# Sigmoid-gated normalised graph propagation with residual and layer norm

A Trainium2 kernel in raw Bass, and a series of changes to it. Each change is traced through the code, then its result is given.

For each of eight batches the kernel symmetrises the 2048 by 2048 adjacency in ten tile steps of four rows: the tensor engine transposes blocks into four `tw` banks, the vector engine adds them to `K` and multiplies by the sigmoid gate held in `A`. The finished lower rows are transposed again through two `kt` banks, and the scalar engine copies them to the mirrored tiles while summing degrees. The vector and GpSimd engines turn degrees into `d` and `z`, and the tensor engine accumulates the products in `yp`; scaling, residual and layer norm follow one and two batches later. Each compute engine runs its own program over 40 rows per batch, with lags placing the later stages. Counting semaphores such as `tw_done`, `sum_done`, `lower_done`, `kt_done` and `upper_done` order every buffer between engines.

## The reference

~~~python
import numpy as np
import jax
import jax.numpy as jnp
def _softmax(x, axis=-1):
    return jax.nn.softmax(x, axis=axis)
def _gelu(x):
    return jax.nn.gelu(x, approximate=True)
def _silu(x):
    return jax.nn.silu(x)
def _sigmoid(x):
    return jax.nn.sigmoid(x)
def _layernorm(x, axis=-1, eps=1e-05):
    m = jnp.mean(x, axis=axis, keepdims=True)
    v = jnp.var(x, axis=axis, keepdims=True)
    return (x - m) / jnp.sqrt(v + eps)
def _scatter_add(tgt, idx, src, axis=0):
    return tgt.at[idx].add(src)
def _segment_sum(src, seg, n):
    return jax.ops.segment_sum(src, seg, n)
kernel_name = 'mk_adj_resnorm_d1_adj_r2_8ff179'
def setup_inputs(seed: int=0):
    np.random.seed(seed)
    _w = jnp.asarray
    def _rec_inputs():
        import jax
        import jax.numpy as jnp
        _gk = jax.random.key(seed)
        x = -0.000929 + 1 * jax.random.normal(jax.random.fold_in(_gk, 1), (8, 2048, 64), jnp.float32)
        _w = (1.0 + jnp.arange(2048, dtype=jnp.float32)) ** (-0.5)
        _w = _w / _w.mean()
        _pij = jnp.clip(0.00390625 * _w[:, None] * _w[None, :], 0.0, 1.0)
        _a = jax.random.uniform(jax.random.fold_in(_gk, 2), (8, 2048, 2048)) < _pij
        _a = jnp.logical_or(_a, jnp.eye(2048, dtype=bool))
        _af = _a.astype(jnp.float32)
        _af = _af * jax.random.uniform(jax.random.fold_in(_gk, 3), (8, 2048, 2048), jnp.float32, 0.05, 1)
        adj = _af
        return (x, adj)
    x, adj = _rec_inputs()
    def _L0_gnn_setup():
        import jax, jax.numpy as jnp
        import numpy as np
        B, N, C, R = (4, 2048, 64, 16)
        EPS = 1e-12
        key = jax.random.key(seed)
        k_x, k_w, k_u = jax.random.split(key, 3)
        x = jax.random.normal(k_x, (B, N, C), dtype=jnp.float32)
        W = jax.random.uniform(k_w, (B, N, N), dtype=jnp.float32)
        U = 0.01 * jax.random.normal(k_u, (N, R), dtype=jnp.float32)
        w_scale = jnp.asarray(1.0, dtype=jnp.float32)
        return {'x': x, 'W': W, 'U': U, 'w_scale': w_scale}
    _L0_gnn_all = _L0_gnn_setup()
    _L0_gnn_in = {k: v for k, v in _L0_gnn_all.items() if k in ('U', 'w_scale')}
    del _L0_gnn_all
    return {'x': x, 'adj': adj, 'L0_gnn_U': _L0_gnn_in['U'], 'L0_gnn_w_scale': _L0_gnn_in['w_scale']}
def reference(x, adj, L0_gnn_U, L0_gnn_w_scale):
    import jax
    import jax.numpy as jnp
    def _L0_gnn_ref(x, W, U, w_scale):
        import jax, jax.numpy as jnp
        import numpy as np
        B, N, C, R = (4, 2048, 64, 16)
        EPS = 1e-12
        Ws = 0.5 * (W + jnp.swapaxes(W, -1, -2))
        A = jax.nn.sigmoid(U @ U.T)
        K = Ws * A[None, :, :]
        deg = jnp.maximum(K.sum(axis=-1), EPS)
        d = jax.lax.rsqrt(deg)
        K = K * d[:, :, None] * d[:, None, :]
        return w_scale * jnp.einsum('bnm,bmc->bnc', K, x)
    x = _layernorm(x + _L0_gnn_ref(x, adj, L0_gnn_U, L0_gnn_w_scale), axis=-1)
    return x
_drawn_inputs = setup_inputs
def setup_inputs(seed=0):
    import zlib
    import numpy as np
    out = dict(_drawn_inputs(seed))
    spreads = {}
    factors = {'L0_gnn_U': 64.0}
    for name, (base, spread) in spreads.items():
        noise = np.random.default_rng([zlib.crc32(name.encode()), seed]).standard_normal(out[name].shape)
        drawn = base * np.exp(spread * noise) if base else spread * noise
        out[name] = jnp.asarray(drawn.astype(out[name].dtype))
    for name, factor in factors.items():
        out[name] = (out[name] * factor).astype(out[name].dtype)
    return out
~~~

## The kernel

This version passes the check below.

~~~python
from contextlib import ExitStack
import numpy as np
import concourse.bass as bass
from concourse import mybir
ALU = mybir.AluOpType
ACT = mybir.ActivationFunctionType
F32 = mybir.dt.float32
F32R = mybir.dt.float32r
AX_X = mybir.AxisListType.X
P = 128
G = 4
UW = G * P
DEG_EPS = 1e-12
LN_EPS = 1e-5
STEPS = [(0, 0), (1, 0), (1, 1), (2, 0), (3, 0), (2, 1), (3, 1), (3, 2), (2, 2), (3, 3)]
FIRST_LOADS = [u for i, j in STEPS for u in (((j, i), (i, j)) if i != j else ((i, j),))]
Z_GROUPS = [(0, G, 4), (G, 2 * G, 6), (2 * G, 3 * G, 8), (3 * G, 4 * G, 9)]
NZ = len(Z_GROUPS)
PAIRS = [((0, 0), (0, 1)), ((0, 2), (0, 3)), ((1, 0), (1, 1)), ((1, 2), (1, 3)),
         ((2, 0), (2, 1)), ((3, 0), (3, 1)), ((2, 2), (2, 3)), ((3, 2), (3, 3))]
PAIR_OF = {u: q for q, pair in enumerate(PAIRS) for u in pair}
Z_OF_PAIR = {0: 0, 2: 1, 4: 2, 5: 3}
LAST_PAIR_OF_Z = [1, 3, 6, 7]
LAST_PAIR_OF_BANK = [5, 7]
LOADS = [(0, 1), (0, 0)] + [u for pair in PAIRS[1:] for u in pair]
def lower_width(step, r):
    i, j = STEPS[step]
    return UW if i != j else P * (r + 1)
def upper_rows(step):
    return G if STEPS[step][0] != STEPS[step][1] else G - 1
LOWER = [(s, r) for s in range(len(STEPS)) for r in range(G)]
UPPER = [(s, r) for s in range(len(STEPS)) for r in range(upper_rows(s))]
NL, NU, NQ = len(LOWER), len(UPPER), len(PAIRS)
TW_RING, KT_RING = 4, 2
UPPERS_TO = [sum(upper_rows(t) for t in range(s + 1)) for s in range(len(STEPS))]
A_AT = [sum(lower_width(*g) for g in LOWER[:n]) for n in range(NL + 1)]
UPPER_LAG = 2
PRODUCT_ROWS = [29, 29, 31, 31, 37, 37, 37, 37, 41, 41, 41, 41, 45, 45, 45, 45, 45, 45, 48, 48, 48, 48, 48, 48, 53, 53, 57, 57, 62, 62, 62, 64]
DEG_ROWS = [25, 34, 40, 43]
Z_ROWS = [26, 37, 43, 45]
KEEP_ROW = 61
SCALE_ROW = 51
COPY_ROWS = [58, 65]
Y_ROWS = [64, 67]
Y_SCALE_ROWS = [64, 67]
ADD_ROWS = [71, 72, 73, 74]
MEAN_ROW = 76
CENTER_ROWS = [76, 77, 78, 79]
SQUARE_ROW = 80
VAR_ROW = 82
DIVIDE_ROWS = [86, 87, 88, 89]
STORE_PAIR = 6
LN_PARTS = 4
X_AFTER = 9
GATES = 3
OWN = sum(row < NL for row in PRODUCT_ROWS[G - 1::G])
def upper_row_of(s, r):
    return (s + 1) * G + r + UPPER_LAG
def gates_before(row):
    return min(NL, 1 + GATES * row // 2) if row else 0
def due(row, lag, clock):
    return clock == NL * lag + row
LAST_PAIRS = [n for n in PAIRS[OWN:] if n[0][1] == 0] + [n for n in PAIRS[OWN:] if n[0][1] != 0]
LAST_BANK0 = sum(n[0][1] == 0 for n in PAIRS[OWN:])
LAST_Y_CHUNK = 2
def kernel_body(nc, x, adj, u, w_scale, out):
    B, N, C = x.shape
    R = u.shape[1]
    NC = N // P
    NU_SIDE = N // UW
    assert N == NU_SIDE * UW and 2 * C == P and 4 * R <= P and NU_SIDE == 4
    with ExitStack() as ctx:
        def sb(name, shape, dt=F32, scope=ctx):
            return scope.enter_context(nc.sbuf_tensor(name, shape, dt))
        def sem(name):
            return ctx.enter_context(nc.semaphore(name))
        with ExitStack() as early:
            ut_a = sb("ut_a", [P, N], F32R, early)
            ut_b = sb("ut_b", [P, N], F32R, early)
            stack_a = sb("stack_a", [P, NC, P], F32, early)
            stack_b = sb("stack_b", [P, NC, P], F32, early)
        place = [(2, 2), (3, 3), (3, 2), (2, 3)]
        place += [n for n in FIRST_LOADS if n not in place]
        K = {n: sb(f"k_{n[0]}{n[1]}", [P, G, UW]) for n in place}
        A = sb("gate", [P, A_AT[NL]])
        xt = sb("xt", [P, NC, C])
        x_keep = sb("x_keep", [P, NC, C])
        z = sb("z", [P, NC, C])
        h = sb("h", [P, NC, C])
        y_sb = sb("y_sb", [P, 2, UW])
        ident = sb("ident", [P, P])
        deg_parts = sb("deg_parts", [P, NC, 5])
        deg = sb("deg", [P, NC])
        d = sb("d", [P, NC])
        f = sb("f", [P, NC])
        minus_half = sb("minus_half", [P, NC])
        mean = sb("mean", [P, NC])
        var = sb("var", [P, NC])
        rstd = sb("rstd", [P, NC])
        ws = sb("ws", [P, 1])
        u_sb = h[:, :, :].rearrange("p n c -> p (n c)")[:, 0:NC * R].rearrange("p (n r) -> p n r", n=NC)
        tw = ctx.enter_context(nc.psum_tensor("tw", [P, TW_RING, UW], F32))
        kt = ctx.enter_context(nc.psum_tensor("kt", [P, KT_RING, UW], F32))
        yp = ctx.enter_context(nc.psum_tensor("yp", [P, 2, UW], F32))
        tw_bank = [g % TW_RING for g in range(NL)]
        assert NL % TW_RING == 0 and NU % KT_RING == 0
        def h_last(k):
            return K[(1, 0)][:, k, :].rearrange("p (n c) -> p n c", c=C)
        loaded = {n: sem(f"loaded_{n[0]}{n[1]}") for n in LOADS}
        h_moved, ws_loaded, x_loaded = sem("h_moved"), sem("ws_loaded"), sem("x_loaded")
        x_kept = sem("x_kept")
        const_ready, ident_ready = sem("const_ready"), sem("ident_ready")
        high_ready, stack_ready = sem("high_ready"), sem("stack_ready")
        ut_done, ut_copied = sem("ut_done"), sem("ut_copied")
        uu_done, gate_ready = sem("uu_done"), sem("gate_ready")
        tw_done, sum_done, lower_done = sem("tw_done"), sem("sum_done"), sem("lower_done")
        kt_done, upper_done = sem("kt_done"), sem("upper_done")
        deg_summed, deg_ready, d_ready, z_ready = sem("deg_summed"), sem("deg_ready"), sem("d_ready"), sem("z_ready")
        prod_done, y_copied, yt_done = sem("prod_done"), sem("y_copied"), sem("yt_done")
        f_ready, y_scaled, h_ready = sem("f_ready"), sem("y_scaled"), sem("h_ready")
        h_summed, mean_ready, centered, squared = sem("h_summed"), sem("mean_ready"), sem("centered"), sem("squared")
        sq_summed, var_ready, rstd_ready, normed = sem("sq_summed"), sem("var_ready"), sem("rstd_ready"), sem("normed")
        UT_BANKS = [(yp, 0), (yp, 1), (tw, 0), (tw, 1), (tw, 2), (tw, 3), (kt, 0), (kt, 1)]
        first_unit = {m: min(q for q, pair in enumerate(PAIRS) for n in pair if n[1] == m) for m in range(NU_SIDE)}
        last_unit = {m: max(q for q, pair in enumerate(PAIRS) for n in pair if n[1] == m) for m in range(NU_SIDE)}
        def rows_of(t, b):
            return t[b, :, :].rearrange("(n p) c -> p n c", p=P)
        def per_row(v, n0, n1):
            return v[:, n0:n1].unsqueeze(2).broadcast_to([P, n1 - n0, C])
        block = ctx.enter_context(nc.Block())
        @block.sync
        def _(sp):
            def load_unit(b, n):
                i, j = n
                src = adj[b, i * UW:(i + 1) * UW, j * UW:(j + 1) * UW].rearrange("(g p) m -> p g m", p=P)
                sp.dma_start(K[n][:, :, :], src).then_inc(loaded[n], 16)
            sp.dma_start(u_sb, u.rearrange("(n p) r -> p n r", p=P)).then_inc(h_moved, 16)
            for k, n in enumerate(FIRST_LOADS):
                if k == X_AFTER:
                    sp.dma_start(xt[:, :, :], rows_of(x, 0)).then_inc(x_loaded, 16)
                if n in ((3, 2), (2, 3)):
                    sp.wait_ge(ut_done, 8)
                if n in ((2, 2), (3, 3)):
                    sp.wait_ge(uu_done, NL)
                load_unit(0, n)
            def load_pair(b, q):
                sp.wait_ge(prod_done, b * NQ + (q + 1 - NQ))
                for n in (LOADS[0:2] if q == 0 else PAIRS[q]):
                    load_unit(b, n)
            def store(b):
                sp.wait_ge(normed, LN_PARTS * (b + 1))
                sp.dma_start(rows_of(out, b), h[:, :, :]).then_inc(h_moved, 16)
            for q in range(NQ):
                load_pair(1, q)
            with sp.Fori(2, B) as b:
                for q in range(NQ):
                    load_pair(b, q)
                    if q == STORE_PAIR:
                        store(b - 2)
            store(B - 2)
            for k in range(2):
                sp.wait_ge(normed, LN_PARTS * (B - 1) + (k + 1))
                sp.dma_start(rows_of(out, B - 1)[:, 8 * k:8 * k + 8, :], h_last(k)).then_inc(h_moved, 16)
            sp.wait_ge(h_moved, 16 * (B + 2))
        @block.gpsimd
        def _(pool):
            nc.gpsimd.memset(ident[:, :], 0.0).then_inc(const_ready, 1)
            pool.wait_ge(const_ready, 1)
            nc.gpsimd.affine_select(out=ident[:, :], in_=ident[:, :], compare_op=ALU.not_equal, fill=1.0,
                                    base=0, pattern=[[-1, P]], channel_multiplier=1).then_inc(ident_ready, 1)
            nc.gpsimd.memset(minus_half[:, :], -0.5).then_inc(const_ready, 1)
            pool.wait_ge(const_ready, 2)
            def part(k):
                return slice(k * NC // LN_PARTS, (k + 1) * NC // LN_PARTS)
            def add_x(b, k):
                if k == 0:
                    pool.wait_ge(x_kept, b + 1)
                pool.wait_ge(y_scaled, 2 * b + (2 * k // LN_PARTS + 1))
                nc.gpsimd.tensor_tensor(h[:, part(k), :], h[:, part(k), :], x_keep[:, part(k), :],
                                        ALU.add).then_inc(h_ready, 1)
            def center(b, k):
                if k == 0:
                    pool.wait_ge(mean_ready, b + 1)
                nc.gpsimd.tensor_tensor(h[:, part(k), :], h[:, part(k), :],
                                        per_row(mean, part(k).start, part(k).stop),
                                        ALU.add).then_inc(centered, 1)
            def spread(b):
                pool.wait_ge(var_ready, b + 1)
                nc.gpsimd.tensor_tensor(rstd[:, :], var[:, :], minus_half[:, :], ALU.pow).then_inc(rstd_ready, 1)
            def divide(b, k):
                if k == 0:
                    pool.wait_ge(rstd_ready, b + 1)
                nc.gpsimd.tensor_tensor(h[:, part(k), :], h[:, part(k), :],
                                        per_row(rstd, part(k).start, part(k).stop),
                                        ALU.mult).then_inc(normed, 1)
            def degrees(b, k):
                pool.wait_ge(deg_ready, NZ * b + (k + 1))
                s = slice(*Z_GROUPS[k][:2])
                nc.gpsimd.tensor_tensor(d[:, s], deg[:, s], minus_half[:, s], ALU.pow).then_inc(d_ready, 1)
            def beside_row(b, row):
                pool.wait_ge(lower_done, b * NL + row)
            def beside(b, row, lag):
                for k in range(NZ):
                    if due(row, lag, DEG_ROWS[k]):
                        degrees(b, k)
                for k in range(LN_PARTS):
                    if due(row, lag, ADD_ROWS[k]):
                        beside_row(b + lag, row)
                        add_x(b, k)
                    if due(row, lag, CENTER_ROWS[k]):
                        beside_row(b + lag, row)
                        center(b, k)
                    if due(row, lag, DIVIDE_ROWS[k]):
                        beside_row(b + lag, row)
                        divide(b, k)
                if due(row, lag, VAR_ROW):
                    spread(b)
            def steps(b, lags):
                for row in range(NL):
                    for lag in range(lags - 1, -1, -1):
                        beside(b - lag, row, lag)
            steps(0, 1)
            steps(1, 2)
            with pool.Fori(2, B) as b:
                steps(b, 3)
            for k in range(NZ):
                if DEG_ROWS[k] >= NL:
                    degrees(B - 1, k)
            for k in range(LN_PARTS):
                if ADD_ROWS[k] >= 2 * NL:
                    add_x(B - 2, k)
            for k in range(LN_PARTS):
                if CENTER_ROWS[k] >= 2 * NL:
                    center(B - 2, k)
            if VAR_ROW >= 2 * NL:
                spread(B - 2)
            for k in range(LN_PARTS):
                if DIVIDE_ROWS[k] >= 2 * NL:
                    divide(B - 2, k)
            pool.wait_ge(normed, LN_PARTS * (B - 1))
            for k in range(2):
                pool.wait_ge(var_ready, B - 1 + (k + 1))
                s = slice(8 * k, 8 * k + 8)
                nc.gpsimd.tensor_tensor(rstd[:, s], var[:, s], minus_half[:, s], ALU.pow).then_inc(rstd_ready, 1)
        @block.tensor
        def _(pe):
            def bank_free(b, g, first):
                before = [n for n in range(g) if tw_bank[n] == tw_bank[g]]
                if before:
                    pe.wait_ge(sum_done, b * NL + (before[-1] + 1))
                elif not first:
                    last = max(n for n in range(NL) if tw_bank[n] == tw_bank[g])
                    pe.wait_ge(sum_done, b * NL + (last + 1 - NL))
            def transpose_adjacency(b, s, r, first):
                i, j = STEPS[s]
                g = s * G + r
                if r == 0:
                    pe.wait_ge(loaded[(j, i)], b * 16 + 16)
                bank_free(b, g, first)
                for c in range(lower_width(s, r) // P):
                    t = pe.transpose(tw[:, tw_bank[g], c * P:(c + 1) * P], K[(j, i)][:, c, r * P:(r + 1) * P],
                                     ident[:, :])
                t.then_inc(tw_done, 1)
            def transpose_rows(b, s, r, first):
                i, j = STEPS[s]
                g = UPPER.index((s, r))
                if r == 0:
                    pe.wait_ge(lower_done, b * NL + G * (s + 1))
                if not first or g >= KT_RING:
                    pe.wait_ge(upper_done, b * NU + (g + 1 - KT_RING))
                chunks = range(G) if i != j else range(r + 1, G)
                for k, c in enumerate(chunks):
                    t = pe.transpose(kt[:, g % KT_RING, k * P:(k + 1) * P], K[(i, j)][:, c, r * P:(r + 1) * P],
                                     ident[:, :])
                t.then_inc(kt_done, 1)
            def product(b, q, c, first):
                if c == 0:
                    if q in Z_OF_PAIR:
                        pe.wait_ge(z_ready, NZ * b + (Z_OF_PAIR[q] + 1))
                    if q == 0 and first:
                        pe.wait_ge(gate_ready, NL)
                    elif q < 2 and not first:
                        pe.wait_ge(y_scaled, 2 * b + (q - 1))
                for n, m in PAIRS[q]:
                    at = (m % 2) * C
                    t = pe.matmul(yp[at:at + C, m // 2, :], z[:, n * G + c, :], K[(n, m)][:, c, :],
                                  start=(q == first_unit[m] and c == 0), stop=(q == last_unit[m] and c == G - 1))
                if c == G - 1:
                    t.then_inc(prod_done, 1)
            def transpose_last_y(k):
                pe.wait_ge(y_copied, 2 * B - 2 + (k + 1))
                if k == 0:
                    pe.wait_ge(sum_done, B * NL)
                for c in range(G):
                    t = pe.transpose(tw[:, k, c * P:(c + 1) * P], K[(0, 0)][:, k, c * P:(c + 1) * P],
                                     ident[:, :])
                t.then_inc(yt_done, 1)
            def transpose_y(b, k):
                pe.wait_ge(y_copied, 2 * b + (k + 1))
                for c in range(G):
                    t = pe.transpose(yp[:, k, c * P:(c + 1) * P], y_sb[:, k, c * P:(c + 1) * P], ident[:, :])
                t.then_inc(yt_done, 1)
            def outer_product(g):
                s, r = LOWER[g]
                i, j = STEPS[s]
                if g >= 2:
                    pe.wait_ge(gate_ready, g - 1)
                w = lower_width(s, r)
                pe.matmul(yp[:, g % 2, 0:w], ut_a[:, (i * G + r) * P:(i * G + r + 1) * P],
                          ut_b[:, j * UW:j * UW + w], start=True, stop=True).then_inc(uu_done, 1)
            def products_at(b, row, lag, first):
                for at in range(NQ * G):
                    if due(row, lag, PRODUCT_ROWS[at]):
                        product(b, at // G, at % G, first)
            def uppers_at(b, row, lag, first):
                for up in UPPER:
                    if due(row, lag, upper_row_of(*up)):
                        transpose_rows(b, *up, first)
            def steps(b, lags):
                for row in range(NL):
                    transpose_adjacency(b, *LOWER[row], lags == 1)
                    for lag in range(lags):
                        for k in range(2):
                            if due(row, lag, Y_ROWS[k]):
                                transpose_y(b - lag, k)
                    if lags == 1:
                        for g in range(gates_before(row), gates_before(row + 1)):
                            outer_product(g)
                    for lag in range(lags - 1, -1, -1):
                        products_at(b - lag, row, lag, lags - lag == 1)
                    for lag in range(lags - 1, -1, -1):
                        uppers_at(b - lag, row, lag, lags - lag == 1)
            pe.wait_ge(ident_ready, 1)
            for k, (dst, bank) in enumerate(UT_BANKS):
                if k < 2:
                    pe.wait_ge(stack_ready, k + 1)
                src = (stack_a, stack_b)[k % 2]
                for n in range(G):
                    t = pe.transpose(dst[:, bank, n * P:(n + 1) * P], src[:, G * (k // 2) + n, :], ident[:, :])
                t.then_inc(ut_done, 1)
            pe.wait_ge(ut_copied, 8)
            steps(0, 1)
            steps(1, 2)
            with pe.Fori(2, B) as b:
                steps(b, 3)
            for row in range(NL):
                uppers_at(B - 1, row, 1, False)
            for q, pair in enumerate(LAST_PAIRS):
                if pair in PAIRS and PAIRS.index(pair) in Z_OF_PAIR:
                    pe.wait_ge(z_ready, NZ * (B - 1) + (Z_OF_PAIR[PAIRS.index(pair)] + 1))
                for c in range(G):
                    if q == LAST_BANK0 and c == LAST_Y_CHUNK:
                        transpose_last_y(0)
                    for n, m in pair:
                        at = (m % 2) * C
                        t = pe.matmul(yp[at:at + C, m // 2, :], z[:, n * G + c, :], K[(n, m)][:, c, :],
                                      start=False, stop=(q in (LAST_BANK0 - 1, NQ - OWN - 1) and c == G - 1))
                t.then_inc(prod_done, 1)
            transpose_last_y(1)
        @block.scalar
        def _(act):
            def gate_row(g):
                w = lower_width(*LOWER[g])
                act.wait_ge(uu_done, g + 1)
                nc.scalar.activation(A[:, A_AT[g]:A_AT[g] + w], yp[:, g % 2, 0:w],
                                     ACT.Sigmoid).then_inc(gate_ready, 1)
            def upper_row(b, s, r):
                i, j = STEPS[s]
                g = UPPER.index((s, r))
                c0, part = (0, i) if i != j else (P * (r + 1), 4)
                n = j * G + r
                act.wait_ge(kt_done, b * NU + (g + 1))
                nc.scalar.activation(K[(j, i)][:, r, c0:UW], kt[:, g % KT_RING, 0:UW - c0], ACT.Copy,
                                     accum_out=deg_parts[:, n, part:part + 1]).then_inc(upper_done, 1)
            def copy_y(b, k, first):
                act.wait_ge(prod_done, b * NQ + (LAST_PAIR_OF_BANK[k] + 1))
                if not first:
                    act.wait_ge(sq_summed, b)
                nc.scalar.activation(y_sb[:, k, :], yp[:, k, :], ACT.Copy).then_inc(y_copied, 1)
            def square(b):
                act.wait_ge(centered, LN_PARTS * (b + 1))
                nc.scalar.activation(y_sb[:, :, :].rearrange("p k w -> p (k w)"),
                                     h[:, :, :].rearrange("p n c -> p (n c)"), ACT.Square).then_inc(squared, 1)
            def keep_x(b, first):
                act.wait_ge(x_loaded, b * 16 + 16)
                if not first:
                    act.wait_ge(h_ready, LN_PARTS * b)
                nc.scalar.activation(x_keep[:, :, :].rearrange("p n c -> p (n c)"),
                                     xt[:, :, :].rearrange("p n c -> p (n c)"), ACT.Copy).then_inc(x_kept, 1)
            def load_x(b):
                act.dma_start(xt[:, :, :], rows_of(x, b)).then_inc(x_loaded, 16)
            def uppers_at(b, row, lag):
                for up in UPPER:
                    if due(row, lag, upper_row_of(*up)):
                        upper_row(b, *up)
            def beside(b, row, lag, first):
                if due(row, lag, KEEP_ROW):
                    keep_x(b, first)
                    act.wait_ge(z_ready, NZ * (b + 1))
                    act.wait_ge(x_kept, b + 1)
                    load_x(b + 1)
                for k in range(2):
                    if due(row, lag, COPY_ROWS[k]):
                        copy_y(b, k, first)
                if due(row, lag, SQUARE_ROW):
                    square(b)
            def steps(b, lags):
                for row in range(NL):
                    if lags == 1:
                        for g in range(gates_before(row), gates_before(row + 1)):
                            gate_row(g)
                    for lag in range(lags - 1, -1, -1):
                        uppers_at(b - lag, row, lag)
                    for lag in range(lags - 1, -1, -1):
                        beside(b - lag, row, lag, lags - lag == 1)
            act.dma_start(ws[:, :], w_scale.partition_broadcast(P)).then_inc(ws_loaded, 16)
            for k in range(4):
                act.wait_ge(ut_done, 2 * k + 2)
                src, bank = UT_BANKS[2 * k + 1]
                nc.scalar.activation(ut_b[:, k * UW:(k + 1) * UW], src[:, bank, :], ACT.Copy).then_inc(ut_copied, 1)
            steps(0, 1)
            steps(1, 2)
            with act.Fori(2, B) as b:
                steps(b, 3)
            for row in range(NL):
                uppers_at(B - 1, row, 1)
            if SQUARE_ROW >= 2 * NL:
                square(B - 2)
            for k in range(2):
                act.wait_ge(prod_done, B * NQ - (len(LAST_PAIRS) - LAST_BANK0 if k == 0 else 0))
                nc.scalar.activation(K[(0, 0)][:, k, :], yp[:, k, :], ACT.Copy).then_inc(y_copied, 1)
                act.wait_ge(centered, LN_PARTS * (B - 1) + (k + 1))
                nc.scalar.activation(K[(0, 1)][:, k, :], K[(1, 0)][:, k, :], ACT.Square).then_inc(squared, 1)
        @block.vector
        def _(dve):
            def add_row(b, g):
                s, r = LOWER[g]
                w = lower_width(s, r)
                row = K[STEPS[s]][:, r, 0:w]
                if r == 0:
                    dve.wait_ge(loaded[STEPS[s]], b * 16 + 16)
                dve.wait_ge(tw_done, b * NL + (g + 1))
                nc.vector.tensor_tensor(row, tw[:, tw_bank[g], 0:w], row, ALU.add).then_inc(sum_done, 1)
            def gate_product(b, g, first):
                s, r = LOWER[g]
                i, j = STEPS[s]
                w = lower_width(s, r)
                row = K[(i, j)][:, r, 0:w]
                if first:
                    dve.wait_ge(gate_ready, g + 1)
                dve.wait_ge(sum_done, b * NL + (g + 1))
                nc.vector.tensor_tensor_reduce(row, row, A[:, A_AT[g]:A_AT[g] + w], 1.0, 0.0, ALU.mult, ALU.add,
                                               deg_parts[:, i * G + r, j:j + 1]).then_inc(lower_done, 1)
            def sum_degrees(b, k):
                n0, n1, top = Z_GROUPS[k]
                dve.wait_ge(lower_done, b * NL + G * (top + 1))
                dve.wait_ge(upper_done, b * NU + UPPERS_TO[top])
                nc.vector.tensor_reduce(deg[:, n0:n1], deg_parts[:, n0:n1, :], AX_X, ALU.add).then_inc(deg_summed, 1)
                dve.wait_ge(deg_summed, NZ * b + (k + 1))
                nc.vector.tensor_scalar(deg[:, n0:n1], deg[:, n0:n1], 0.5, DEG_EPS, ALU.mult,
                                        ALU.max).then_inc(deg_ready, 1)
            def make_z(b, k, first):
                n0, n1, _ = Z_GROUPS[k]
                dve.wait_ge(d_ready, NZ * b + (k + 1))
                dve.wait_ge(x_loaded, b * 16 + 16)
                if not first:
                    dve.wait_ge(prod_done, b * NQ + (LAST_PAIR_OF_Z[k] + 1 - NQ))
                nc.vector.tensor_tensor(z[:, n0:n1, :], xt[:, n0:n1, :], per_row(d, n0, n1),
                                        ALU.mult).then_inc(z_ready, 1)
            def scale(b):
                dve.wait_ge(d_ready, NZ * b + NZ)
                nc.vector.tensor_scalar(f[:, :], d[:, :], ws[:, 0:1], 0.5, ALU.mult, ALU.mult).then_inc(f_ready, 1)
            def scale_y(b, k):
                if k == 0:
                    dve.wait_ge(f_ready, b + 1)
                    dve.wait_ge(h_moved, b * 16 + 16)
                dve.wait_ge(yt_done, 2 * b + (k + 1))
                src = yp[:, k, :].rearrange("p (c half e) -> p half c e", c=G, half=2)
                fk = f[:, 8 * k:8 * k + 8].rearrange("p (half c) -> p half c", half=2).unsqueeze(3)
                dst = h[:, 8 * k:8 * k + 8, :].rearrange("p (half c) e -> p half c e", half=2)
                nc.vector.tensor_tensor(dst, src, fk.broadcast_to([P, 2, G, C]),
                                        ALU.mult).then_inc(y_scaled, 1)
            def row_mean(b):
                dve.wait_ge(h_ready, LN_PARTS * (b + 1))
                nc.vector.tensor_reduce(mean[:, :], h[:, :, :], AX_X, ALU.add).then_inc(h_summed, 1)
                dve.wait_ge(h_summed, b + 1)
                nc.vector.tensor_scalar(mean[:, :], mean[:, :], -1.0 / C, None, ALU.mult).then_inc(mean_ready, 1)
            def row_var(b):
                dve.wait_ge(squared, b + 1)
                nc.vector.tensor_reduce(var[:, :], y_sb[:, :, :].rearrange("p k (n c) -> p (k n) c", c=C), AX_X,
                                        ALU.add).then_inc(sq_summed, 1)
                dve.wait_ge(sq_summed, b + 1)
                nc.vector.tensor_scalar(var[:, :], var[:, :], 1.0 / C, LN_EPS, ALU.mult,
                                        ALU.add).then_inc(var_ready, 1)
            def beside(b, row, lag, first):
                for k in range(2):
                    if due(row, lag, Y_SCALE_ROWS[k]):
                        scale_y(b, k)
                if due(row, lag, MEAN_ROW):
                    row_mean(b)
                if due(row, lag, VAR_ROW):
                    row_var(b)
                for k in range(NZ):
                    if due(row, lag, DEG_ROWS[k]):
                        sum_degrees(b, k)
                    if due(row, lag, Z_ROWS[k]):
                        make_z(b, k, first)
                if due(row, lag, SCALE_ROW):
                    scale(b)
            def steps(b, lags):
                for g in range(NL):
                    add_row(b, g)
                    if g:
                        gate_product(b, g - 1, lags == 1)
                    elif lags > 1:
                        gate_product(b - 1, NL - 1, lags == 2)
                    for lag in range(lags - 1, -1, -1):
                        beside(b - lag, g, lag, lags - lag == 1)
            def finish_last(k):
                s, hk, done = slice(8 * k, 8 * k + 8), h_last(k), B - 1 + (k + 1)
                parts_done = LN_PARTS * (B - 1) + (k + 1)
                dve.wait_ge(yt_done, 2 * B - 2 + (k + 1))
                src = tw[:, k, :].rearrange("p (c half e) -> p half c e", c=G, half=2)
                fk = f[:, s].rearrange("p (half c) -> p half c", half=2).unsqueeze(3)
                nc.vector.tensor_tensor(hk.rearrange("p (half c) e -> p half c e", half=2), src,
                                        fk.broadcast_to([P, 2, G, C]), ALU.mult).then_inc(y_scaled, 1)
                dve.wait_ge(y_scaled, 2 * B - 2 + (k + 1))
                nc.vector.tensor_tensor(hk, hk, xt[:, s, :], ALU.add).then_inc(h_ready, 1)
                dve.wait_ge(h_ready, parts_done)
                if k == 0:
                    dve.wait_ge(centered, LN_PARTS * (B - 1))
                nc.vector.tensor_reduce(mean[:, s], hk, AX_X, ALU.add).then_inc(h_summed, 1)
                dve.wait_ge(h_summed, done)
                nc.vector.tensor_scalar(mean[:, s], mean[:, s], -1.0 / C, None, ALU.mult).then_inc(mean_ready, 1)
                dve.wait_ge(mean_ready, done)
                nc.vector.tensor_tensor(hk, hk, per_row(mean, 8 * k, 8 * k + 8), ALU.add).then_inc(centered, 1)
                dve.wait_ge(squared, done)
                if k == 0:
                    dve.wait_ge(rstd_ready, B - 1)
                nc.vector.tensor_reduce(var[:, s], K[(0, 1)][:, k, :].rearrange("p (n c) -> p n c", c=C), AX_X,
                                        ALU.add).then_inc(sq_summed, 1)
                dve.wait_ge(sq_summed, done)
                nc.vector.tensor_scalar(var[:, s], var[:, s], 1.0 / C, LN_EPS, ALU.mult,
                                        ALU.add).then_inc(var_ready, 1)
                dve.wait_ge(rstd_ready, done)
                nc.vector.tensor_tensor(hk, hk, per_row(rstd, 8 * k, 8 * k + 8), ALU.mult).then_inc(normed, 1)
            nc.vector.memset(deg_parts[:, :, :], 0.0)
            nc.vector.memset(stack_a[:, :, 4 * R:P], 0.0)
            nc.vector.memset(stack_b[:, :, 4 * R:P], 0.0)
            dve.wait_ge(h_moved, 16)
            for part, t in ((0, stack_a), (2, stack_a), (0, stack_b), (1, stack_b)):
                last = nc.vector.tensor_copy(t[:, :, part * R:(part + 1) * R].bitcast(F32R), u_sb)
            last.then_inc(high_ready, 1)
            dve.wait_ge(high_ready, 1)
            high = stack_a[:, :, 0:R]
            for t, parts in ((stack_a, (1, 3)), (stack_b, (2, 3))):
                for part in parts:
                    last = nc.vector.tensor_tensor(t[:, :, part * R:(part + 1) * R], u_sb, high, ALU.subtract)
                last.then_inc(stack_ready, 1)
            for k in range(4):
                dve.wait_ge(ut_done, 2 * k + 1)
                src, bank = UT_BANKS[2 * k]
                nc.vector.tensor_copy(ut_a[:, k * UW:(k + 1) * UW], src[:, bank, :]).then_inc(ut_copied, 1)
            dve.wait_ge(ws_loaded, 16)
            steps(0, 1)
            steps(1, 2)
            with dve.Fori(2, B) as b:
                steps(b, 3)
            gate_product(B - 1, NL - 1, False)
            for k in range(NZ):
                if DEG_ROWS[k] >= NL:
                    sum_degrees(B - 1, k)
                if Z_ROWS[k] >= NL:
                    make_z(B - 1, k, False)
            for k in range(2):
                if Y_SCALE_ROWS[k] >= 2 * NL:
                    scale_y(B - 2, k)
            if MEAN_ROW >= 2 * NL:
                row_mean(B - 2)
            if VAR_ROW >= 2 * NL:
                row_var(B - 2)
            scale(B - 1)
            dve.wait_ge(f_ready, B)
            for k in range(2):
                finish_last(k)
_INS = ["x", "adj", "L0_gnn_U", "L0_gnn_w_scale"]
def kernel(**inputs):
    import concourse.bacc as bacc
    from concourse.bass_utils import run_bass_kernel_spmd
    nc = bacc.Bacc("TRN2", target_bir_lowering=False, num_devices=1, dynamic_dma_scratch_size=4096)
    arrays, args = {}, []
    for name in _INS:
        a = np.ascontiguousarray(inputs[name])
        if a.ndim == 0:
            a = a.reshape(1)
        arrays[f"in_{name}_dram"] = a
        args.append(nc.dram_tensor(f"in_{name}_dram", a.shape, mybir.dt.from_np(a.dtype), kind="ExternalInput").ap())
    shape = inputs["x"].shape
    args.append(nc.dram_tensor("out_dram", shape, mybir.dt.from_np(np.dtype("float32")), kind="ExternalOutput").ap())
    kernel_body(nc, *args)
    result = run_bass_kernel_spmd(nc, [arrays], core_ids=[0])
    return result.results[0]["out_dram"]
~~~

## The check

Each version is built for the chip and then run in the instruction-level simulator with its race detector on. The run must end, and the outputs must be finite and agree with the reference within bounds. A version can fail by a data race (a PSUM bank conflict among them), a semaphore race, a deadlock, NaN or inf, wrong values, a read of memory that it has not written, or a refusal by the build. The simulator fills memory that was never written with NaN and refuses most reads of bytes that still belong to an earlier tile.

## Change 1, to the kernel above

~~~diff
--- before.py
+++ after.py
@@ -369,7 +369,7 @@
                 g = UPPER.index((s, r))
                 c0, part = (0, i) if i != j else (P * (r + 1), 4)
                 n = j * G + r
-                act.wait_ge(kt_done, b * NU + (g + 1))
+                act.wait_ge(kt_done, b * NU + (g + 1 + (r % 2 == 0 and r + 1 < upper_rows(s))))
                 nc.scalar.activation(K[(j, i)][:, r, c0:UW], kt[:, g % KT_RING, 0:UW - c0], ACT.Copy,
                                      accum_out=deg_parts[:, n, part:part + 1]).then_inc(upper_done, 1)
             def copy_y(b, k, first):
~~~

The scalar engine's `upper_row` now waits, at an even row whose step has a next row, until `kt_done` counts that next row's transposes too. Two things are to be checked: whether `transpose_rows` can fill the next `kt` bank while `upper_done` still lacks the held row, and whether no wait the tensor engine meets before that row needs a scalar instruction queued behind the held `upper_row`.

Upper rows alternate between two banks by `g % KT_RING`. For index g+1, `transpose_rows` waits on `upper_done` for b*36 + (g+2-2), which is b*36 + g. Rows 0 to g-1 supply that count, the held row g is not among them, and its bank is the other one. Row g+1 can be filled and `kt_done` reaches g+2, the count that row g awaits.

A held row has even r, so it falls on an even row 2m and its partner on 2m+1. In the first batch, up to row 25, the tensor engine meets `outer_product` 3m+2 and 3m+3 there, needing `gate_ready` 3m+2. That is `gate_row(3m+1)`, of row 2m, issued before `uppers_at`. At row 27 `transpose_y` needs the `copy_y` of row 25.

The `sum_done` wait needs vector row 2m-3. The product at row 29 needs nothing later than `make_z` of row 26, and in later batches the product at row 37 needs `scale_y` of row 27. The vector engine's `upper_done` waits at rows 25, 34, 40 and 43 need scalar rows 25, 33, 40 and 44. Each lies ahead of the held row concerned, so no circle forms.

Verdict: it passes the check.

Result: the version passed the check.

## Change 2, to the kernel above

~~~diff
--- before.py
+++ after.py
@@ -9,7 +9,9 @@
 AX_X = mybir.AxisListType.X
 P = 128
 G = 4
+H = P // 2
 UW = G * P
+HALF_ROW = UW // 2
 DEG_EPS = 1e-12
 LN_EPS = 1e-5
 STEPS = [(0, 0), (1, 0), (1, 1), (2, 0), (3, 0), (2, 1), (3, 1), (3, 2), (2, 2), (3, 3)]
@@ -103,6 +105,11 @@
         kt = ctx.enter_context(nc.psum_tensor("kt", [P, KT_RING, UW], F32))
         yp = ctx.enter_context(nc.psum_tensor("yp", [P, 2, UW], F32))
         tw_bank = [g % TW_RING for g in range(NL)]
+        def tw_banks(g):
+            return [tw[:, tw_bank[g] // 2 * 2 + h, :] for h in range(2)]
+        def whole_rows(t, slot, chunks):
+            return (t[:, :, HALF_ROW * slot:HALF_ROW * slot + H * chunks]
+                    .rearrange("p h (c e) -> p c h e", e=H))
         assert NL % TW_RING == 0 and NU % KT_RING == 0
         def h_last(k):
             return K[(1, 0)][:, k, :].rearrange("p (n c) -> p n c", c=C)
@@ -115,6 +122,7 @@
         uu_done, gate_ready = sem("uu_done"), sem("gate_ready")
         tw_done, sum_done, lower_done = sem("tw_done"), sem("sum_done"), sem("lower_done")
         kt_done, upper_done = sem("kt_done"), sem("upper_done")
+        banks_taken = sem("banks_taken")
         deg_summed, deg_ready, d_ready, z_ready = sem("deg_summed"), sem("deg_ready"), sem("d_ready"), sem("z_ready")
         prod_done, y_copied, yt_done = sem("prod_done"), sem("y_copied"), sem("yt_done")
         f_ready, y_scaled, h_ready = sem("f_ready"), sem("y_scaled"), sem("h_ready")
@@ -251,28 +259,35 @@
                 elif not first:
                     last = max(n for n in range(NL) if tw_bank[n] == tw_bank[g])
                     pe.wait_ge(sum_done, b * NL + (last + 1 - NL))
+            def transpose_halves(dst, at, blocks):
+                for k, block in enumerate(blocks):
+                    for h in range(2):
+                        t = pe.transpose(dst[h][:, at + k * H:at + (k + 1) * H], block[H * h:H * h + H, :],
+                                         ident[H * h:H * h + H, H * h:H * h + H])
+                return t
             def transpose_adjacency(b, s, r, first):
                 i, j = STEPS[s]
-                g = s * G + r
                 if r == 0:
                     pe.wait_ge(loaded[(j, i)], b * 16 + 16)
-                bank_free(b, g, first)
-                for c in range(lower_width(s, r) // P):
-                    t = pe.transpose(tw[:, tw_bank[g], c * P:(c + 1) * P], K[(j, i)][:, c, r * P:(r + 1) * P],
-                                     ident[:, :])
-                t.then_inc(tw_done, 1)
+                bank_free(b, s * G + r + 1, first)
+                pe.sem_inc(banks_taken, 1)
+                for row in (r, r + 1):
+                    g = s * G + row
+                    transpose_halves(tw_banks(g), HALF_ROW * (g % 2),
+                                     [K[(j, i)][:, c, row * P:(row + 1) * P] for c in range(lower_width(s, row) // P)]
+                                     ).then_inc(tw_done, 1)
             def transpose_rows(b, s, r, first):
                 i, j = STEPS[s]
                 g = UPPER.index((s, r))
                 if r == 0:
                     pe.wait_ge(lower_done, b * NL + G * (s + 1))
-                if not first or g >= KT_RING:
-                    pe.wait_ge(upper_done, b * NU + (g + 1 - KT_RING))
-                chunks = range(G) if i != j else range(r + 1, G)
-                for k, c in enumerate(chunks):
-                    t = pe.transpose(kt[:, g % KT_RING, k * P:(k + 1) * P], K[(i, j)][:, c, r * P:(r + 1) * P],
-                                     ident[:, :])
-                t.then_inc(kt_done, 1)
+                if not first or g:
+                    pe.wait_ge(upper_done, b * NU + g)
+                pe.sem_inc(banks_taken, 1)
+                for row in range(r, min(r + 2, upper_rows(s))):
+                    transpose_halves([kt[:, h, :] for h in range(2)], HALF_ROW * (row % 2),
+                                     [K[(i, j)][:, c, row * P:(row + 1) * P]
+                                      for c in (range(G) if i != j else range(row + 1, G))]).then_inc(kt_done, 1)
             def product(b, q, c, first):
                 if c == 0:
                     if q in Z_OF_PAIR:
@@ -314,11 +329,12 @@
                         product(b, at // G, at % G, first)
             def uppers_at(b, row, lag, first):
                 for up in UPPER:
-                    if due(row, lag, upper_row_of(*up)):
+                    if up[1] % 2 == 0 and due(row, lag, upper_row_of(*up)):
                         transpose_rows(b, *up, first)
             def steps(b, lags):
                 for row in range(NL):
-                    transpose_adjacency(b, *LOWER[row], lags == 1)
+                    if row % 2 == 0:
+                        transpose_adjacency(b, *LOWER[row], lags == 1)
                     for lag in range(lags):
                         for k in range(2):
                             if due(row, lag, Y_ROWS[k]):
@@ -369,8 +385,9 @@
                 g = UPPER.index((s, r))
                 c0, part = (0, i) if i != j else (P * (r + 1), 4)
                 n = j * G + r
-                act.wait_ge(kt_done, b * NU + (g + 1))
-                nc.scalar.activation(K[(j, i)][:, r, c0:UW], kt[:, g % KT_RING, 0:UW - c0], ACT.Copy,
+                act.wait_ge(kt_done, b * NU + (g - r % 2 + min(2, upper_rows(s) - r // 2 * 2)))
+                nc.scalar.activation(K[(j, i)][:, r, c0:UW].rearrange("p (c h e) -> p c h e", h=2, e=H),
+                                     whole_rows(kt[:, 0:2, :], r % 2, (UW - c0) // P), ACT.Copy,
                                      accum_out=deg_parts[:, n, part:part + 1]).then_inc(upper_done, 1)
             def copy_y(b, k, first):
                 act.wait_ge(prod_done, b * NQ + (LAST_PAIR_OF_BANK[k] + 1))
@@ -436,11 +453,12 @@
             def add_row(b, g):
                 s, r = LOWER[g]
                 w = lower_width(s, r)
-                row = K[STEPS[s]][:, r, 0:w]
+                row = K[STEPS[s]][:, r, 0:w].rearrange("p (c h e) -> p c h e", h=2, e=H)
                 if r == 0:
                     dve.wait_ge(loaded[STEPS[s]], b * 16 + 16)
-                dve.wait_ge(tw_done, b * NL + (g + 1))
-                nc.vector.tensor_tensor(row, tw[:, tw_bank[g], 0:w], row, ALU.add).then_inc(sum_done, 1)
+                dve.wait_ge(tw_done, b * NL + (g // 2 * 2 + 2))
+                nc.vector.tensor_tensor(row, whole_rows(tw[:, tw_bank[g] // 2 * 2:tw_bank[g] // 2 * 2 + 2, :], g % 2, w // P),
+                                        row, ALU.add).then_inc(sum_done, 1)
             def gate_product(b, g, first):
                 s, r = LOWER[g]
                 i, j = STEPS[s]
~~~

Adjacency and upper transposes become 64-row halves, two rows at a time, each half in its own bank of a pair, and readers reassemble rows through `whole_rows`. Two things are to be checked: whether `whole_rows` returns each row's columns in the order `transpose_halves` wrote them, and whether the waits on `tw_done`, `sum_done`, `kt_done` and `upper_done` keep readers and writers of a shared bank pair apart.

`transpose_halves` puts half h of chunk c into bank h, columns 256*slot + 64c onward, where slot is the row's parity. `whole_rows` takes both banks from `HALF_ROW * slot` and reorders them as "p h (c e) -> p c h e", while the row of `K` is split as "p (c h e) -> p c h e". Column c*128 + h*64 + e meets its own value. Four chunks fill 256 columns, so the slots are disjoint, and each row tile keeps to its own bank.

For even g, `bank_free` with g+1 waits for `sum_done` g-2, which covers rows g-4 and g-3, the pair's last readers. The first pairs of a later batch wait for b*40-2 and b*40, covering rows 36 to 39. `add_row` waits for `tw_done` `g // 2 * 2 + 2`, both rows of the pair.

Before filling `kt`, `transpose_rows` waits for `upper_done` b*36 + g, every earlier row. `upper_row` waits for g+2 at the first row of a pair and g+1 at a second or lone row. Matmuls complete in program order, so a count on the last half covers both. Readers and writers stay apart.

Verdict: it passes the check.

Result: the version passed the check.

## Change 3, on top of change 1

~~~diff
--- before.py
+++ after.py
@@ -9,6 +9,7 @@
 AX_X = mybir.AxisListType.X
 P = 128
 G = 4
+H = P // 2
 UW = G * P
 DEG_EPS = 1e-12
 LN_EPS = 1e-5
@@ -247,32 +248,57 @@
             def bank_free(b, g, first):
                 before = [n for n in range(g) if tw_bank[n] == tw_bank[g]]
                 if before:
-                    pe.wait_ge(sum_done, b * NL + (before[-1] + 1))
+                    sums = b * NL + (before[-1] + 1)
+                    pe.wait_ge(ident_ready, 1)
+                    pe.wait_ge(sum_done, sums)
                 elif not first:
                     last = max(n for n in range(NL) if tw_bank[n] == tw_bank[g])
-                    pe.wait_ge(sum_done, b * NL + (last + 1 - NL))
+                    sums = b * NL + (last + 1 - NL)
+                    pe.wait_ge(ident_ready, 1)
+                    pe.wait_ge(sum_done, sums)
+            def half(dst, src, h):
+                return pe.transpose(dst[:, H * h:H * h + H], src[H * h:H * h + H, :],
+                                    ident[H * h:H * h + H, H * h:H * h + H])
+            def transpose_two(a, b, done):
+                for h in range(2):
+                    for k in range(max(len(a), len(b))):
+                        if k < len(a):
+                            t = half(*a[k], h)
+                            if h == 1 and k == len(a) - 1:
+                                t.then_inc(done, 1)
+                        if k < len(b):
+                            t = half(*b[k], 1 - h)
+                            if h == 1 and k == len(b) - 1:
+                                t.then_inc(done, 1)
+            def adjacency_blocks(s, r):
+                i, j = STEPS[s]
+                return [(tw[:, tw_bank[s * G + r], c * P:(c + 1) * P], K[(j, i)][:, c, r * P:(r + 1) * P])
+                        for c in range(lower_width(s, r) // P)]
             def transpose_adjacency(b, s, r, first):
                 i, j = STEPS[s]
-                g = s * G + r
                 if r == 0:
                     pe.wait_ge(loaded[(j, i)], b * 16 + 16)
-                bank_free(b, g, first)
-                for c in range(lower_width(s, r) // P):
-                    t = pe.transpose(tw[:, tw_bank[g], c * P:(c + 1) * P], K[(j, i)][:, c, r * P:(r + 1) * P],
-                                     ident[:, :])
-                t.then_inc(tw_done, 1)
+                bank_free(b, s * G + r + 1, first)
+                transpose_two(adjacency_blocks(s, r), adjacency_blocks(s, r + 1), tw_done)
+            def row_blocks(s, r):
+                i, j = STEPS[s]
+                bank = UPPER.index((s, r)) % KT_RING
+                return [(kt[:, bank, k * P:(k + 1) * P], K[(i, j)][:, c, r * P:(r + 1) * P])
+                        for k, c in enumerate(range(G) if i != j else range(r + 1, G))]
             def transpose_rows(b, s, r, first):
-                i, j = STEPS[s]
-                g = UPPER.index((s, r))
+                g, two = UPPER.index((s, r)), r + 1 < upper_rows(s)
                 if r == 0:
                     pe.wait_ge(lower_done, b * NL + G * (s + 1))
-                if not first or g >= KT_RING:
-                    pe.wait_ge(upper_done, b * NU + (g + 1 - KT_RING))
-                chunks = range(G) if i != j else range(r + 1, G)
-                for k, c in enumerate(chunks):
-                    t = pe.transpose(kt[:, g % KT_RING, k * P:(k + 1) * P], K[(i, j)][:, c, r * P:(r + 1) * P],
-                                     ident[:, :])
-                t.then_inc(kt_done, 1)
+                free_from = b * NU + (g + two + 1 - KT_RING)
+                pe.wait_ge(ident_ready, 1)
+                if not first or g + two >= KT_RING:
+                    pe.wait_ge(upper_done, free_from)
+                if not two:
+                    transpose_two(row_blocks(s, r), [], kt_done)
+                elif len(row_blocks(s, r)) == len(row_blocks(s, r + 1)):
+                    transpose_two(row_blocks(s, r), row_blocks(s, r + 1), kt_done)
+                else:
+                    transpose_two(row_blocks(s, r + 1), row_blocks(s, r), kt_done)
             def product(b, q, c, first):
                 if c == 0:
                     if q in Z_OF_PAIR:
@@ -296,10 +322,10 @@
                                      ident[:, :])
                 t.then_inc(yt_done, 1)
             def transpose_y(b, k):
-                pe.wait_ge(y_copied, 2 * b + (k + 1))
-                for c in range(G):
-                    t = pe.transpose(yp[:, k, c * P:(c + 1) * P], y_sb[:, k, c * P:(c + 1) * P], ident[:, :])
-                t.then_inc(yt_done, 1)
+                copies = 2 * b + (k + 1)
+                pe.wait_ge(ident_ready, 1)
+                pe.wait_ge(y_copied, copies)
+                transpose_two([(yp[:, k, c * P:(c + 1) * P], y_sb[:, k, c * P:(c + 1) * P]) for c in range(G)], [], yt_done)
             def outer_product(g):
                 s, r = LOWER[g]
                 i, j = STEPS[s]
@@ -314,11 +340,12 @@
                         product(b, at // G, at % G, first)
             def uppers_at(b, row, lag, first):
                 for up in UPPER:
-                    if due(row, lag, upper_row_of(*up)):
+                    if up[1] % 2 == 0 and due(row, lag, upper_row_of(*up)):
                         transpose_rows(b, *up, first)
             def steps(b, lags):
                 for row in range(NL):
-                    transpose_adjacency(b, *LOWER[row], lags == 1)
+                    if row % 2 == 0:
+                        transpose_adjacency(b, *LOWER[row], lags == 1)
                     for lag in range(lags):
                         for k in range(2):
                             if due(row, lag, Y_ROWS[k]):
~~~

The tensor engine now transposes in 64-row halves, interleaving two rows through `transpose_two`, while `transpose_y` and a lone upper row pass an empty second list. Two things are to be checked: whether every `tw_done` or `kt_done` count a reader awaits implies its own row is complete, and whether halves from different row tiles never write one PSUM bank at once in any `transpose_two` call.

In `transpose_two` list `a` raises `done` at its last block in the second pass, and `b` at its own last block. Adjacency rows satisfy len(a) <= len(b), so the first `tw_done` count is row r and the second is r+1. For unequal upper rows the lists are swapped, but `upper_row` waits for both counts. Each awaited count covers its row.

At step 0, r = 0, `lower_width` gives `a` one block and `b` two. The first pass writes the lower half of `a` to `tw[:, 0, 0:64]` from partitions 0-63, then two upper halves of `b` to bank 1. The second pass begins with the upper half of `a`, from partitions 64-127, into columns 64 to 127 of bank 0. Both writes cover all 128 output partitions.

No wait stands inside `transpose_two`. The Trainium skill's PSUM page says different row tiles must not access one bank together and leaves that synchronisation to software; program order alone does not separate concurrent tiles. `transpose_y` with its empty list shares the fault in `yp`, but the adjacency call of row 0 comes first. The two writes to bank 0 race.

Verdict: it fails with a data race.

Result: the version failed with a data race.

~~~text
PsumBankConflict: PSUM bank conflict (core 0): PE WRITE(tw) and the earlier PE WRITE(tw) both use PSUM bank 0, partitions 0-31, and nothing orders them: the earlier instruction is PE instruction #33 and engine PE is only synchronized with PE instructions through #32. PSUM collision: two Tensor Engine matmuls from different row tiles (stationary operands at SBUF partitions 0 and 64, tiling mode 64x128) write the same PSUM bank quadrant (partitions 0-127 and 0-127) without ordering. The PE array runs different row tiles of one tiling mode concurrently; on trn2 this is NRT error 1004 (PSUM_COLLISION) at 4 or more fp32 columns per matmul and silently wrong sums at 1-2 columns. Order the two with a semaphore wait, or put them on different banks. (neuron-cc's scheduler fences such pairs, in a pass concourse does not run; Tile serializes the accesses to each PSUM bank.)
[cut]
~~~
